# A change to a kernel

A Trainium2 kernel in raw Bass. Each change is traced through the code before it is run; then its result is given, and at the end why.

## The inputs

From the reference program:

~~~python
kernel_name = 'mk_gnn_preln_d4_gnn_r32_a97d9e'
~~~

The reference program's inputs, by name, type and shape:

~~~text
x: float32 [50000, 128]
src: int32 [50000]
dst: int32 [50000]
edge_attr_128: float32 [50000, 128]
edge_attr_32: float32 [50000, 32]
edge_type_8: int32 [50000]
L0_gnn_W1: float32 [256, 128]
L0_gnn_b1: float32 [128]
L0_gnn_W2: float32 [128, 128]
L0_gnn_b2: float32 [128]
L1_gnn_Wk: float32 [128, 128]
L1_gnn_bk: float32 [128]
L1_gnn_Wv: float32 [128, 128]
L1_gnn_bv: float32 [128]
L1_gnn_Wo: float32 [128, 128]
L1_gnn_bo: float32 [128]
L1_gnn_bn1_g: float32 [128]
L1_gnn_bn1_b: float32 [128]
L1_gnn_W1: float32 [256, 128]
L1_gnn_b1: float32 [256]
L1_gnn_W2: float32 [128, 256]
L1_gnn_b2: float32 [128]
L1_gnn_bn2_g: float32 [128]
L1_gnn_bn2_b: float32 [128]
L2_gnn_W_node: float32 [128, 128]
L2_gnn_W_center_node: float32 [128, 128]
L2_gnn_W_concat_node: float32 [256, 128]
L2_gnn_W_edge: float32 [32, 128]
L2_gnn_ln_weight: float32 [128]
L2_gnn_ln_bias: float32 [128]
L3_gnn_weight: float32 [8, 128, 128]
L3_gnn_bias: float32 [128]
~~~

## The kernel

This version passes the check below. Parts that the changes do not touch are left out, as marked.

~~~python
from contextlib import ExitStack
import numpy as np
import concourse.bass as bass
from concourse import mybir
ALU = mybir.AluOpType
ACT = mybir.ActivationFunctionType
F32 = mybir.dt.float32
BF16 = mybir.dt.bfloat16
I32 = mybir.dt.int32
P = 128
D = 128
TILES = 4
ROWS = TILES * P
# ... lines 14 to 16 left out
EDGE_DIM = 32
EPS = 1e-5
SLOPE = (1.0 / 8.0 + 1.0 / 3.0) / 2.0
# ... lines 20 to 25 stand in the diff
ENDING = 2
def steps_of(rows):
    s = rows // ROWS + 1
    return max(PEEL + UNROLL, -(-(s - ENDING) // UNROLL) * UNROLL) + ENDING
class Sizes:
    def __init__(self, nodes, edges):
        self.nodes = nodes
        self.steps = steps_of(max(nodes, edges))
        self.rows = self.steps * ROWS
def run_steps(eng, body, steps, lag):
    for i in range(PEEL):
        body(i, i % UNROLL)
    with eng.Fori(PEEL, steps - ENDING - UNROLL + 1, UNROLL) as i:
        for u in range(UNROLL):
            body(i + u, u)
    for i in range(steps - ENDING, steps + lag):
        body(i, i % UNROLL)
def live(j, steps):
    return not isinstance(j, int) or 0 <= j < steps
def begun(j):
    return not isinstance(j, int) or j >= 0
def moved(j, u, dmas=1):
    return (j - u % SLOTS) * (16 * dmas // SLOTS) + 16 * dmas
def all_moved(steps, u, dmas=1):
    return len(range(u, steps, SLOTS)) * 16 * dmas
def at(slots, u):
    return slots[u % len(slots)]
def rows_of(table, i):
    return table.rearrange("(s p t) d -> s p (t d)", p=P, t=TILES)[bass.ds(i, 1), :, :].rearrange(
        "s p c -> (s p) c")
# ... lines 56 to 66 left out
def flat(tile):
    return tile[:, :, :].rearrange("p t c -> p (t c)")
def spread(cols, n):
    return cols.unsqueeze(2).broadcast_to([cols.shape[0], cols.shape[1], n])
class Phase:
# ... lines 72 to 75 left out
    def slots(self, n, name, shape, dt=F32):
        return [self.sb(f"{name}{u}", shape, dt) for u in range(n)]
# ... lines 78 to 81 left out
    def sem(self, name):
        self.sems.append(self.nc.alloc_semaphore(f"{self.name}_{name}"))
        return self.sems[-1]
    def dma_sems(self, name, n=SLOTS):
        return [self.sem(f"{name}{u}") for u in range(n)]
    def loaded(self, name, shape, dt=F32):
        return self.slots(4, name, shape, dt), self.dma_sems(name + "_in")
    def made(self, name, shape, n=2, dt=F32):
        return self.slots(n, name, shape, dt), self.sem(name + "_ready")
# ... lines 91 to 97 left out
class Norm:
# ... lines 99 to 106 left out
    def moments_of(self, dve, x, i, u):
# ... lines 108 to 113 left out
        dve.sem_inc(self.turn, 1)
# ... lines 115 to 123 left out
    def scale_of(self, dve, i, u, used, weight=None):
# ... lines 125 to 135 left out
        dve.scalar_tensor_tensor(at(self.shift, u)[:, :], at(self.moments, u)[:, :, 0], -1.0, at(self.rstd, u)[:, :],
                                 ALU.mult, ALU.mult).then_inc(self.shift_done, 1)
# ... lines 138 to 147 left out
        self.ident = tile("ident", [D, D])
# ... lines 149 to 178 left out
        self.ln_w_rep = tile("ln_w_rep", [P, TILES, D])
        self.ln_b_rep = tile("ln_b_rep", [P, TILES, D])
        self.place = tile("place", [P, TILES])
        self.dump_row = tile("dump_row", [P, TILES])
        self.place_row = tile("place_row", [P, ROWS])
# ... lines 184 to 199 left out
def prepare(nc, size, a, scratch, out, k):
    S = size.steps
    with Phase(nc, "prep") as ph:
# ... lines 203 to 221 left out
        zero = ph.sb("zero", [P, TILES * MEAN_COLS])
# ... lines 223 to 245 left out
        block = ph.ctx.enter_context(nc.Block())
        @block.sync
        def _(sp):
# ... lines 249 to 265 left out
            for tile, src in ((k.b2_rep, a["L0_b2"]), (k.ln_w_rep, a["L2_ln_w"]), (k.ln_b_rep, a["L2_ln_b"])):
# ... lines 267 to 274 left out
        def _(act):
            act.wait_ge(lists_in, 5 * 16)
            act.wait_ge(weights_in, 16 * (21 + 4 * TILES))
# ... lines 278 to 284 stand in the diff
        @block.gpsimd
        def _(pool):
            pool.memset(zero[:, :], 0.0).then_inc(zero_ready, 1)
            pool.memset(k.ident[:, :], 0.0).then_inc(consts, 1)
            pool.wait_ge(consts, 1)
            pool.affine_select(out=k.ident[:, :], in_=k.ident[:, :], compare_op=ALU.not_equal, fill=1.0, base=0,
                               pattern=[[-1, P]], channel_multiplier=1).then_inc(consts, 1)
            pool.memset(k.ones32[:, :], 1.0).then_inc(consts, 1)
            pool.memset(k.ones_row[:, :], 1.0).then_inc(consts, 1)
            pool.memset(k.eps[:, :], EPS).then_inc(consts, 1)
            pool.iota(offset_i[:, :, :], [[-HEAD_DIM, HEADS], [0, HEAD_DIM]], base=0, channel_multiplier=1
                      ).then_inc(consts, 1)
            pool.iota(place_i[:, :], [[P, TILES]], base=1, channel_multiplier=1).then_inc(consts, 1)
            pool.iota(place_row_i[:, :], [[1, ROWS]], base=1, channel_multiplier=0).then_inc(consts, 1)
            pool.iota(edge_i[:, :], [[1, ROWS]], base=0, channel_multiplier=ROWS).then_inc(consts, 1)
        @block.tensor
        def _(pe):
            pe.wait_ge(consts, 9)
            for n in range(2):
                pe.wait_ge(rel_sums_ready, 2 * n + 1)
                pe.transpose(ps_a[0:32, 1, 0:S], totals[:, n, :], k.ident[0:S, 0:S]).then_inc(flipped, 1)
                if n == 1:
                    pe.transpose(ps_a[0:32, 2, 0:S], totals[:, 2, :], k.ident[0:S, 0:S]).then_inc(flipped, 1)
                pe.wait_ge(rel_sums_ready, 2 * n + 2)
                if n == 0:
                    pe.transpose(ps_b[0:S, 0, 0:32], carried[:, 0, 0:S], k.ident[0:32, 0:32]).then_inc(flipped, 1)
                else:
                    pe.transpose(ps_b[0:S, 1, 0:32], carried[:, 1, 0:S], k.ident[0:32, 0:32]).then_inc(flipped, 1)
                    pe.transpose(ps_b[0:S, 2, 0:32], carried[:, 2, 1:S + 1], k.ident[0:32, 0:32]).then_inc(flipped, 1)
# ... lines 314 to 323 left out
        def _(dve):
# ... lines 325 to 357 left out
            dve.sem_inc(rel_sums_ready, 1)
# ... lines 359 to 362 left out
            dve.sem_inc(rel_sums_ready, 1)
# ... lines 364 to 376 left out
            dve.sem_inc(rel_sums_ready, 1)
# ... lines 378 to 384 left out
            dve.sem_inc(rel_sums_ready, 1)
# ... lines 386 to 388 left out
            for r in range(RELS):
                done(dve.tensor_scalar(work[:, :], starts[:, r, :], carry[:, 1, r:r + 1], -FAR, ALU.max, ALU.add))
                done(dve.scalar_tensor_tensor(work2[:, :], ends[:, r, :], carry[:, 2, r:r + 1], work[:, :],
                                              ALU.min, ALU.subtract))
                done(dve.scalar_tensor_tensor(work2[:, :], raw[:, 3, :], float(r), work2[:, :], ALU.is_equal,
                                              ALU.mult))
                done(dve.tensor_tensor(inv_rel[:, :], inv_rel[:, :], work2[:, :], ALU.add))
            done(dve.reciprocal(inv_rel[:, :], inv_rel[:, :]))
            done(dve.tensor_scalar(inv_deg[:, :], inv_deg[:, :], carry[:, 1, RELS:RELS + 1], None, ALU.max))
            dve.tensor_scalar(first_at[:, :], inv_deg[:, :], 1.0, None, ALU.add)
            done(dve.scalar_tensor_tensor(inv_deg[:, :], edge_at[:, :], 1.0, inv_deg[:, :], ALU.add, ALU.subtract))
            done(dve.reciprocal(inv_deg[:, :], inv_deg[:, :]))
            dve.sem_inc(rel_sums_ready, 1)
# ... lines 402 to 409 left out
            dve.tensor_tensor(k.w2_plus_one[:, :], w2[:, :], k.ident[:, :], ALU.add)
            dve.sem_inc(tables_done, 1)
def gather(pool, tile, table, idx, col, sem):
    for t in range(TILES):
        pool.indirect_dma_start(out=tile[:, t, :], out_offset=None, in_=table,
                                in_offset=bass.IndirectOffsetOnAxis(ap=idx[:, col + t:col + t + 1], axis=0)
                                ).then_inc(sem, 16)
def scatter(pool, table, tile, idx, bound, sem):
    for t in range(TILES):
# ... lines 419 to 426 stand in the diff
    S = size.steps
    with Phase(nc, "e0") as ph:
        idx, idx_in = ph.loaded("idx", [P, 2 * TILES], I32)
        edge, edge_in = ph.loaded("edge", [D, ROWS])
        col, col_in = ph.loaded("col", [1, 2, ROWS], BF16)
        row, row_in = ph.loaded("row", [P, 4 * TILES], I32)
        x, x_in = ph.loaded("x", [P, TILES, D])
        h, h_ready = ph.made("h", [P, TILES, D])
        ht, ht_ready = ph.made("ht", [D, TILES, P])
        msg, msg_ready = ph.made("msg", [D, ROWS])
        run, run_ready = ph.made("run", [D, ROWS])
        res, res_ready = ph.made("res", [P, TILES, MEAN_COLS], 4)
        edge32, edge32_in = ph.loaded("edge32", [EDGE_DIM, ROWS])
        gate, gate_ready = ph.made("gate", [P, TILES, D], 4)
        gate_done, gate_out = ph.sem("gate_done"), ph.dma_sems("gate_out")
        zero, zero_ready = ph.sb("zero", [P, ROWS]), ph.sem("zero_ready")
        zeroed = ph.dma_sems("zeroed")
        scattered = ph.dma_sems("scattered")
        pool_turn = ph.sem("pool_turn")
# ... lines 446 to 449 left out
        block = ph.ctx.enter_context(nc.Block())
        @block.sync
        def _(sp):
            def body(i, u):
                if live(i, S):
                    if begun(i - 4):
                        sp.wait_ge(at(x_in, u), moved(i - 4, u, TILES))
                    sp.dma_start(at(idx, u)[:, :], idx_of(a, i)).then_inc(at(idx_in, u), 16)
# ... lines 458 to 471 left out
                if live(i, S):
                    sp.dma_start(rows_of(scratch["at_first"], i), zero[:, :]).then_inc(at(zeroed, u), 16)
            sp.wait_ge(zero_ready, 1)
            run_steps(sp, body, S, 1)
            for u in range(SLOTS):
                sp.wait_ge(zeroed[u], all_moved(S, u))
        @block.gpsimd
        def _(pool):
            def body(i, u):
                if live(i, S):
                    pool.wait_ge(at(idx_in, u), moved(i, u))
                    if begun(i - 4):
                        pool.wait_ge(h_ready, i - 3)
                    pool.sem_inc(pool_turn, 1)
                    gather(pool, at(x, u), a["x"], at(idx, u), 0, at(x_in, u))
                j = i - 4
                if live(j, S):
                    pool.wait_ge(res_ready, j + 1)
                    pool.sem_inc(pool_turn, 1)
                    scatter(pool, scratch["mean"], at(res, u), at(row, u), size.rows - 1, at(scattered, u))
            run_steps(pool, body, S, 4)
            for u in range(SLOTS):
                pool.wait_ge(scattered[u], all_moved(S, u, TILES))
        @block.vector
        def _(dve):
            dve.memset(zero[:, :], 0.0).then_inc(zero_ready, 1)
            def body(i, u):
# ... lines 499 to 514 left out
                if live(j, S):
# ... lines 516 to 522 left out
                    dve.tensor_tensor_scan(at(run, u - 1)[:, :], flat(at(ps_k, u - 1)), at(msg, u - 1)[:, :], before,
                                           ALU.mult, ALU.add).then_inc(run_ready, 1)
            run_steps(dve, body, S, 2)
        @block.scalar
        def _(act):
            def body(i, u):
                j = i - 1
                if live(j, S):
                    act.wait_ge(gate_ready, j + 1)
                    act.dma_start(rows_of(scratch["gate"], j), flat(at(gate, u - 1))).then_inc(at(gate_out, u - 1), 16)
# ... lines 533 to 551 left out
            for u in range(SLOTS):
                act.wait_ge(gate_out[u], all_moved(S, u))
# ... lines 554 to 594 left out
def mean_nodes(nc, size, a, scratch, k):
    S = size.steps
    with Phase(nc, "n0") as ph:
# ... lines 598 to 607 left out
        zero, zero_ready, zeroed = ph.sb("zero", [P, ROWS]), ph.sem("zero_ready"), ph.sem("zeroed")
        pool_turn = ph.sem("pool_turn")
        norm = Norm(ph, "norm")
        block = ph.ctx.enter_context(nc.Block())
        @block.sync
        def _(sp):
            def body(i, u):
                if live(i, S):
                    if begun(i - 4):
                        sp.wait_ge(biased_ready, i - 3)
                    sp.dma_start(flat(at(mean, u)), rows_of(scratch["mean"], i)).then_inc(at(mean_in, u), 16)
                    if begun(i - 4):
                        sp.wait_ge(x1_ready, i - 3)
                    sp.dma_start(flat(at(x, u)), rows_of(a["x"], i)).then_inc(at(x_in, u), 16)
            run_steps(sp, body, S, 0)
        @block.gpsimd
        def _(pool):
            def body(i, u):
                j = i - 1
                if live(j, S):
                    pool.wait_ge(first_edge_ready, j + 1)
                    pool.wait_ge(h1_ready, j + 1)
                    pool.sem_inc(pool_turn, 1)
                    scatter(pool, scratch["at_first"], at(h1, u - 1), at(first_edge, u - 1), size.rows - 1,
                            at(scattered, u - 1))
            run_steps(pool, body, S, 1)
            for u in range(SLOTS):
                pool.wait_ge(scattered[u], all_moved(S, u, TILES))
        @block.vector
        def _(dve):
            dve.memset(zero[:, :], 0.0).then_inc(zero_ready, 1)
            def body(i, u):
                if live(i, S):
# ... lines 641 to 651 left out
                    dve.scalar_tensor_tensor(at(first_edge, u)[:, :], place, -1.0, at(absent, u)[:, :], ALU.add,
                                             ALU.add).then_inc(first_edge_ready, 1)
# ... lines 654 to 657 left out
                if live(i, S):
# ... lines 659 to 661 left out
                    dve.scalar_tensor_tensor(at(leaky, u)[:, :, :], at(biased, u)[:, :, :], SLOPE,
                                             at(biased, u)[:, :, :], ALU.mult, ALU.max).then_inc(leaky_ready, 1)
# ... lines 664 to 675 left out
        def _(act):
            def body(i, u):
                j = i - 1
                if live(j, S):
# ... lines 680 to 685 left out
                    act.dma_start(rows_of(scratch["x1"], j), flat(at(x1, u - 1))).then_inc(at(x1_out, u - 1), 16)
                if live(i, S):
                    norm.std_of(act, k, i, u)
                if live(i - 2, S):
                    act.wait_ge(h1_ready, i - 1)
                    act.dma_start(rows_of(scratch["h1"], i - 2), flat(at(h1, u - 2))).then_inc(at(h1_out, u - 2), 16)
                    act.dma_start(rows_of(scratch["att"], i - 2), zero[:, :]).then_inc(zeroed, 16)
            act.wait_ge(zero_ready, 1)
            run_steps(act, body, S, 2)
            for u in range(SLOTS):
                act.wait_ge(x1_out[u], all_moved(S, u))
                act.wait_ge(h1_out[u], all_moved(S, u))
            act.wait_ge(zeroed, 16 * S)
def attention_edges(nc, size, a, scratch, k):
    S = size.steps
    with Phase(nc, "e1") as ph:
        idx, idx_in = ph.loaded("idx", [P, 2 * TILES], I32)
# ... lines 703 to 723 left out
        res, res_ready = ph.made("res", [P, TILES, D], 4)
        zero, zero_ready = ph.sb("zero", [P, ROWS]), ph.sem("zero_ready")
# ... lines 726 to 728 left out
        pool_turn, top_carried = ph.sem("pool_turn"), ph.sem("top_carried")
# ... lines 730 to 732 left out
        ps_hs, ps_hd, ps_k, ps_v, ps_r, ps_f, ps_s = (ph.ps(n) for n in ("hs", "hd", "k", "v", "r", "f", "s"))
        ps_d = ph.ps("d")
        block = ph.ctx.enter_context(nc.Block())
        @block.sync
        def _(sp):
            def body(i, u):
                if live(i, S):
# ... lines 740 to 743 left out
                    if begun(i - 4):
                        sp.wait_ge(at(hs_in, u), moved(i - 4, u, TILES))
                    sp.dma_start(at(idx, u)[:, :], idx_of(a, i)).then_inc(at(idx_in, u), 16)
# ... lines 747 to 753 stand in the diff
                    if begun(j - 4):
                        sp.wait_ge(at(scattered, u - 3), moved(j - 4, u - 3, TILES))
                    sp.dma_start(at(row, u - 3)[:, :], row_values_of(scratch, j)).then_inc(at(row_in, u - 3), 16)
            sp.wait_ge(zero_ready, 1)
            run_steps(sp, body, S, 3)
            for u in range(SLOTS):
                sp.wait_ge(zeroed[u], all_moved(S, u))
        @block.gpsimd
        def _(pool):
            def body(i, u):
                if live(i, S):
                    pool.wait_ge(at(idx_in, u), moved(i, u))
                    if begun(i - 4):
                        pool.wait_ge(hs_turned, i - 3)
                    pool.sem_inc(pool_turn, 1)
                    gather(pool, at(hs, u), scratch["h1"], at(idx, u), 0, at(hs_in, u))
                j = i - 5
                if live(j, S):
                    pool.wait_ge(at(row_in, u - 5), moved(j, u - 5))
                    pool.wait_ge(res_ready, j + 1)
                    pool.sem_inc(pool_turn, 1)
                    scatter(pool, scratch["att"], at(res, u - 5), at(row, u - 5), size.rows - 1, at(scattered, u - 5))
            run_steps(pool, body, S, 5)
            for u in range(SLOTS):
                pool.wait_ge(scattered[u], all_moved(S, u, TILES))
        @block.vector
        def _(dve):
            dve.memset(zero[:, :], 0.0).then_inc(zero_ready, 1)
            dve.memset(minus_low[:, :], -LOW).then_inc(minus_low_ready, 1)
            dve.memset(top[0][:, 0:1], 0.0).then_inc(top_carried, 1)
            def body(i, u):
# ... lines 785 to 794 left out
                if live(j, S):
# ... lines 796 to 806 left out
                    dve.tensor_tensor(at(pv, u)[:, :], at(v, u - 2)[:, :], e[:, 0, :], ALU.mult).then_inc(pv_ready, 1)
# ... lines 808 to 856 left out
                if live(i, S):
# ... lines 858 to 861 left out
                    dve.scalar_tensor_tensor(at(kq, u)[:, :], flat(ps_k), k.bk[:, :], at(hdt, u)[:, :], ALU.add,
                                             ALU.mult).then_inc(kq_ready, 1)
            run_steps(dve, body, S, 3)
        @block.scalar
        def _(act):
            act.wait_ge(minus_low_ready, 1)
            def body(i, u):
# ... lines 869 to 889 left out
                if live(j, S):
# ... lines 891 to 893 left out
                    act.activation(at(res, u - 4)[:, :, :], ps_r[:, :, :], ACT.Copy).then_inc(res_ready, 1)
# ... lines 895 to 973 left out
def attention_nodes(nc, size, scratch, k):
    S = size.steps
    with Phase(nc, "n1") as ph:
# ... lines 977 to 983 left out
        block = ph.ctx.enter_context(nc.Block())
        @block.sync
        def _(sp):
            def body(i, u):
                if live(i, S):
                    if begun(i - 4):
                        sp.wait_ge(total_ready, i - 3)
                    sp.dma_start(flat(at(h1, u)), rows_of(scratch["h1"], i)).then_inc(at(h1_in, u), 16)
                    sp.dma_start(flat(at(att, u)), rows_of(scratch["att"], i)).then_inc(at(att_in, u), 16)
            run_steps(sp, body, S, 0)
        @block.vector
        def _(dve):
            def body(i, u):
                if live(i, S):
                    dve.wait_ge(at(h1_in, u), moved(i, u))
                    dve.wait_ge(at(att_in, u), moved(i, u))
                    if begun(i - 2):
                        dve.wait_ge(turned, i - 1)
                    dve.tensor_tensor(at(total, u)[:, :, :], at(h1, u)[:, :, :], at(att, u)[:, :, :], ALU.add
                                      ).then_inc(total_ready, 1)
                j = i - 1
                if live(j, S):
                    cols = valid_columns(size, at(tt, u - 1), j)
                    if cols is not None:
                        dve.wait_ge(tt_ready, j + 1)
                        dve.bn_stats(k.bn_stats1[:, bass.ds(j, 1), :].rearrange("p a c -> p (a c)"), cols
                                     ).then_inc(stats_done, 1)
            run_steps(dve, body, S, 1)
        @block.tensor
        def _(pe):
            def body(i, u):
                if live(i, S):
                    pe.wait_ge(total_ready, i + 1)
                    if begun(i - 2):
                        pe.wait_ge(tt_ready, i - 1)
                    for t in range(TILES):
                        ins = pe.transpose(at(ps_t, u)[:, t, :], at(total, u)[:, t, :], k.ident[:, :])
                    ins.then_inc(turned, 1)
            run_steps(pe, body, S, 0)
        @block.scalar
        def _(act):
            def body(i, u):
                if live(i, S):
                    act.wait_ge(turned, i + 1)
                    if begun(i - 4):
                        act.wait_ge(at(tt_out, u), moved(i - 4, u))
                    if begun(i - 4):
                        act.wait_ge(stats_done, i - 3)
                    act.activation(at(tt, u)[:, :, :], at(ps_t, u)[:, :, :], ACT.Identity, bias=k.bo[:, :]
                                   ).then_inc(tt_ready, 1)
                j = i - 1
                if live(j, S):
                    act.wait_ge(tt_ready, j + 1)
                    act.dma_start(cols_of(scratch["tt"], j), flat(at(tt, u - 1))).then_inc(at(tt_out, u - 1), 16)
            run_steps(act, body, S, 1)
            for u in range(SLOTS):
                act.wait_ge(tt_out[u], all_moved(S, u))
class BatchNorm:
# ... lines 1042 to 1046 left out
    def vector(self, dve):
# ... lines 1048 to 1054 left out
        dve.tensor_tensor(self.shift[:, :], self.mv[:, 0:1], self.scale[:, :], ALU.mult).then_inc(self.step, 1)
# ... lines 1056 to 1062 left out
def feed_forward(nc, size, scratch, k):
    S = size.steps
    with Phase(nc, "ff") as ph:
# ... lines 1066 to 1074 left out
        block = ph.ctx.enter_context(nc.Block())
        @block.sync
        def _(sp):
            def body(i, u):
                if live(i, S):
                    if begun(i - 4):
                        sp.wait_ge(hb_ready, i - 3)
                    sp.dma_start(at(tt, u)[:, :], cols_of(scratch["tt"], i)).then_inc(at(tt_in, u), 16)
                j = i - 4
                if live(j, S):
                    sp.wait_ge(ut_ready, j + 1)
                    sp.dma_start(cols_of(scratch["ut"], j), flat(at(ut, u))).then_inc(at(ut_out, u), 16)
            run_steps(sp, body, S, 4)
            for u in range(SLOTS):
                sp.wait_ge(ut_out[u], all_moved(S, u))
# ... lines 1090 to 1132 left out
        def _(dve):
            bn.vector(dve)
            def body(i, u):
                j = i - 2
                if live(j, S):
                    dve.wait_ge(down_done, j + 1)
                    if begun(j - 4):
                        dve.wait_ge(at(ut_out, u - 2), moved(j - 4, u - 2))
                    if begun(j - 4):
                        dve.wait_ge(stats_done, j - 3)
                    dve.scalar_tensor_tensor(at(ut, u - 2)[:, :, :], at(ps_u, u)[:, :, :], k.ff_b2[:, :],
                                             at(hb, u - 2)[:, :, :], ALU.add, ALU.add).then_inc(ut_ready, 1)
                    cols = valid_columns(size, at(ut, u - 2), j)
                    if cols is not None:
                        dve.wait_ge(ut_ready, j + 1)
                        dve.bn_stats(k.bn_stats2[:, bass.ds(j, 1), :].rearrange("p a c -> p (a c)"), cols
                                     ).then_inc(stats_done, 1)
            run_steps(dve, body, S, 2)
def second_norm_nodes(nc, size, scratch, k):
    S = size.steps
    with Phase(nc, "n3") as ph:
# ... lines 1154 to 1156 left out
        x2, x2_ready = ph.made("x2", [P, TILES, D], 4)
# ... lines 1158 to 1160 left out
        pool_turn = ph.sem("pool_turn")
# ... lines 1162 to 1168 left out
        block = ph.ctx.enter_context(nc.Block())
        @block.sync
        def _(sp):
            def body(i, u):
                if live(i, S):
                    if begun(i - 4):
                        sp.wait_ge(vt_ready, i - 3)
                    sp.dma_start(at(ut, u)[:, :], cols_of(scratch["ut"], i)).then_inc(at(ut_in, u), 16)
                    if begun(i - 4):
                        sp.wait_ge(x2_ready, i - 3)
                    sp.dma_start(flat(at(x1, u)), rows_of(scratch["x1"], i)).then_inc(at(x1_in, u), 16)
                j = i - 5
                if live(j, S):
                    sp.wait_ge(own_ready, j + 1)
                    sp.dma_start(rows_of(scratch["sum"][0:size.rows, :], j), flat(at(own, u - 5))
                                 ).then_inc(at(own_out, u - 5), 16)
            run_steps(sp, body, S, 5)
            for u in range(SLOTS):
                sp.wait_ge(own_out[u], all_moved(S, u))
        @block.gpsimd
        def _(pool):
            def body(i, u):
                j = i - 3
                if live(j, S):
                    pool.wait_ge(first_edge_ready, j + 1)
                    pool.wait_ge(h2_ready, j + 1)
                    pool.sem_inc(pool_turn, 1)
                    scatter(pool, scratch["at_first"], at(h2, u - 3), at(first_edge, u - 3), size.rows - 1,
                            at(scattered, u - 3))
            run_steps(pool, body, S, 3)
            for u in range(SLOTS):
                pool.wait_ge(scattered[u], all_moved(S, u, TILES))
        @block.scalar
        def _(act):
            bn.scalar(act, k)
            def body(i, u):
# ... lines 1205 to 1217 left out
                if live(j, S):
                    act.wait_ge(x2_ready, j + 1)
                    act.dma_start(rows_of(scratch["x2"], j), flat(at(x2, u - 2))).then_inc(at(x2_out, u - 2), 16)
# ... lines 1221 to 1224 left out
                    norm.apply(act, at(h2, u - 2), at(x2, u - 2), ACT.Relu, j, u - 2).then_inc(h2_ready, 1)
# ... lines 1226 to 1229 left out
            for u in range(SLOTS):
                act.wait_ge(x2_out[u], all_moved(S, u))
# ... lines 1232 to 1260 left out
        def _(dve):
            bn.vector(dve)
            def body(i, u):
# ... lines 1264 to 1266 left out
                if live(j, S):
# ... lines 1268 to 1273 left out
                    dve.tensor_tensor(at(x2, u - 1)[:, :, :], at(ps_v, u - 1)[:, :, :], at(x1, u - 1)[:, :, :],
                                      ALU.add).then_inc(x2_ready, 1)
# ... lines 1276 to 1281 left out
                    norm.moments_of(dve, at(x2, u - 1), j, u - 1)
# ... lines 1283 to 1289 left out
def gated_edges(nc, size, a, scratch, k):
    S = size.steps
    with Phase(nc, "e2") as ph:
        idx, idx_in = ph.loaded("idx", [P, 2 * TILES], I32)
        gate, gate_in = ph.loaded("gate", [P, TILES, D])
        keys, keys_in = ph.loaded("keys", [P, ROWS], I32)
        col, col_in = ph.loaded("col", [1, 2, ROWS], BF16)
        hd, hd_in = ph.loaded("hd", [P, TILES, D])
        keep, keep_ready = ph.made("keep", [D, ROWS])
# ... lines 1299 to 1306 stand in the diff
        shift, shift_ready = ph.made("shift", [P, TILES])
# ... lines 1308 to 1314 stand in the diff
        keep_spread = ph.sem("keep_spread")
        ps_s, ps_r = ph.banks("s"), ph.banks("r")
        ps_t, ps_f, ps_p = (ph.ps(n) for n in ("t", "f", "p"))
        block = ph.ctx.enter_context(nc.Block())
        @block.sync
        def _(sp):
            def body(i, u):
                if live(i, S):
# ... lines 1323 to 1331 left out
                    sp.dma_start(at(idx, u)[:, :], idx_of(a, i)).then_inc(at(idx_in, u), 16)
                    if begun(i - 4):
                        sp.wait_ge(msg_ready, i - 3)
                    sp.dma_start(flat(at(gate, u)), rows_of(scratch["gate"], i)).then_inc(at(gate_in, u), 16)
                    if begun(i - 4):
                        sp.wait_ge(same_ready, i - 3)
                    sp.dma_start(at(keys, u)[:, :], a["src_lin"][bass.ds(i, 1), :].rearrange(
# ... lines 1339 to 1341 left out
        def _(pool):
            def body(i, u):
                j = i - 4
# ... lines 1345 to 1358 stand in the diff
                j = i - 1
                if live(j, S):
                    dve.wait_ge(proj_done, j + 1)
# ... lines 1362 to 1364 left out
                    dve.tensor_tensor(at(msg, u - 1)[:, :, :], ps_p[:, :, :], at(gate, u - 1)[:, :, :], ALU.mult
                                      ).then_inc(msg_ready, 1)
                    dve.wait_ge(same_ready, j + 1)
                    if begun(j - 1):
# ... lines 1369 to 1375 stand in the diff
                                      ).then_inc(gap_ready, 1)
                if live(i, S):
                    dve.wait_ge(at(idx_in, u), moved(i, u))
                    if begun(i - 2):
                        dve.wait_ge(shift_ready, i - 1)
                    dve.tensor_copy(at(mine, u)[:, :], at(idx, u)[:, 0:TILES]).then_inc(mine_ready, 1)
# ... lines 1382 to 1388 left out
                    dve.tensor_tensor_scan(flat(at(hdt, u)), at(keep, u)[:, :], flat(ps_t), before, ALU.mult, ALU.add
# ... lines 1390 to 1394 left out
                if live(i, S):
                    dve.wait_ge(at(keys_in, u), moved(i, u))
                    dve.wait_ge(mine_ready, i + 1)
                    if begun(i - 4):
                        dve.wait_ge(sums_done, i - 3)
# ... lines 1400 to 1406 stand in the diff
                    dve.wait_ge(gap_ready, j + 1)
                    dve.wait_ge(chosen_ready, j + 1)
                    dve.tensor_tensor(at(shift, u - 1)[:, :], at(gap, u - 1)[:, :], at(chosen, u - 1)[:, :], ALU.mult
# ... lines 1410 to 1416 stand in the diff
        @block.scalar
        def _(act):
            def body(i, u):
# ... lines 1420 to 1422 left out
                        act.wait_ge(hdt_ready, i - 1)
                    act.activation(at(keep, u)[:, :], flat(ps_f), ACT.Copy).then_inc(keep_ready, 1)
                j = i - 3
# ... lines 1426 to 1432 stand in the diff
                    act.wait_ge(sums_done, j + 1)
                    if begun(j - 2):
                        act.wait_ge(out_done, j - 1)
                    act.activation(at(sums, u)[:, :, :], at(ps_s, u)[:, :, :], ACT.Copy).then_inc(sums_ready, 1)
            run_steps(act, body, S, 3)
        @block.tensor
        def _(pe):
            def body(i, u):
# ... lines 1441 to 1448 left out
                if live(i, S):
# ... lines 1450 to 1452 left out
                    for t in range(TILES):
                        ins = pe.transpose(ps_t[:, t, :], at(hd, u)[:, t, :], k.ident[:, :])
# ... lines 1455 to 1470 left out
                if live(j, S):
                    pe.wait_ge(msg_ready, j + 1)
                    pe.wait_ge(same_ready, j + 1)
# ... lines 1474 to 1488 stand in the diff
        xb, xb_ready = ph.made("xb", [P, TILES, D], 4)
        x3, x3_ready = ph.made("x3", [P, TILES, D], 4)
# ... lines 1491 to 1497 stand in the diff
        @block.sync
        def _(sp):
            def body(i, u):
# ... lines 1501 to 1533 stand in the diff
                j = i - 3
                if live(j, S):
                    pe.wait_ge(x3_ready, j + 1)
                    if begun(j - 2):
                        pe.wait_ge(base_ready, j - 1)
                    pe.matmul(flat(at(ps_b, u - 3)), k.ident[:, :], flat(at(x3, u - 3)), start=True, stop=False)
                    pe.matmul(flat(at(ps_b, u - 3)), k.ones32[:, :], flat(k.rel_b_row), start=False, stop=True
                              ).then_inc(base_done, 1)
# ... lines 1542 to 1551 stand in the diff
        def _(dve):
            def body(i, u):
                if live(i - 1, S):
                    norm.scale_of(dve, i - 1, u - 1, zn_ready)
# ... lines 1556 to 1563 stand in the diff
                        dve.wait_ge(at(x3_out, u - 2), moved(j - 4, u - 2))
                    if begun(j - 4):
                        dve.wait_ge(base_done, j - 3)
                    dve.tensor_tensor(at(x3, u - 2)[:, :, :], at(zw, u)[:, :, :], at(xb, u - 2)[:, :, :], ALU.add
                                      ).then_inc(x3_ready, 1)
            run_steps(dve, body, S, 2)
        @block.scalar
        def _(act):
            def body(i, u):
                if live(i - 1, S):
                    if begun(i - 3):
                        act.wait_ge(zw_ready, i - 2)
                    norm.apply(act, at(zn, u - 1), at(ps_z, u - 1), ACT.Identity, i - 1, u - 1).then_inc(zn_ready, 1)
                j = i - 3
                if live(j, S):
                    act.wait_ge(x3_ready, j + 1)
                    act.dma_start(rows_of(scratch["x3"], j), flat(at(x3, u - 3))).then_inc(at(x3_out, u - 3), 16)
# ... lines 1581 to 1589 left out
                if live(j, S):
                    act.wait_ge(base_ready, j + 1)
                    act.dma_start(rows_of(out[0:size.rows, :], j), flat(at(base, u - 5))
                                  ).then_inc(at(base_out, u - 5), 16)
            run_steps(act, body, S, 5)
            for u in range(SLOTS):
                act.wait_ge(x3_out[u], all_moved(S, u))
                act.wait_ge(base_out[u], all_moved(S, u))
def relation_edges(nc, size, a, scratch, out, k):
    S = size.steps
    with Phase(nc, "e3") as ph:
        idx, idx_in = ph.loaded("idx", [P, 2 * TILES], I32)
# ... lines 1602 to 1608 left out
        msg, msg_ready = ph.made("msg", [D, ROWS])
        run, run_ready = ph.made("run", [D, ROWS])
        res, res_ready = ph.made("res", [P, TILES, D], 4)
        target, target_ready = ph.made("target", [P, TILES], 4, I32)
        added = ph.dma_sems("added")
        pool_turn = ph.sem("pool_turn")
# ... lines 1615 to 1619 left out
        block = ph.ctx.enter_context(nc.Block())
        @block.sync
        def _(sp):
            def body(i, u):
                if live(i, S):
                    if begun(i - 4):
                        sp.wait_ge(at(xs_in, u), moved(i - 4, u, TILES))
                    sp.dma_start(at(idx, u)[:, :], idx_of(a, i)).then_inc(at(idx_in, u), 16)
# ... lines 1628 to 1640 left out
        def _(pool):
            def body(i, u):
                if live(i, S):
                    pool.wait_ge(at(idx_in, u), moved(i, u))
                    if begun(i - 4):
                        pool.wait_ge(part_ready, i - 3)
                    pool.sem_inc(pool_turn, 1)
                    gather(pool, at(xs, u), scratch["x3"], at(idx, u), 0, at(xs_in, u))
                j = i - 5
                if live(j, S):
                    pool.wait_ge(target_ready, j + 1)
                    pool.wait_ge(res_ready, j + 1)
# ... lines 1653 to 1659 stand in the diff
        @block.vector
        def _(dve):
            def body(i, u):
# ... lines 1663 to 1666 left out
                if live(j, S):
# ... lines 1668 to 1674 left out
                    dve.tensor_tensor_scan(at(run, u - 3)[:, :], flat(at(ps_k, u - 3)), at(msg, u - 3)[:, :], before,
                                           ALU.mult, ALU.add).then_inc(run_ready, 1)
                    dve.wait_ge(at(again_in, u - 3), moved(j, u - 3))
                    if begun(j - 4):
                        dve.wait_ge(at(added, u - 3), moved(j - 4, u - 3, TILES))
                    dve.tensor_tensor(at(target, u - 3)[:, :], at(again, u - 3)[:, 0:TILES], k.dump_row[:, :],
# ... lines 1681 to 1696 left out
        def _(act):
            def body(i, u):
                j = i - 3
                if live(j, S):
# ... lines 1701 to 1703 left out
                    act.activation(at(msg, u - 3)[:, :], flat(at(ps_m, u - 3)), ACT.Copy).then_inc(msg_ready, 1)
# ... lines 1705 to 1707 left out
                if live(j, S):
                    act.wait_ge(out_done, j + 1)
                    if begun(j - 4):
                        act.wait_ge(at(added, u), moved(j - 4, u, TILES))
                    act.activation(at(res, u)[:, :, :], at(ps_r, u)[:, :, :], ACT.Copy).then_inc(res_ready, 1)
# ... lines 1713 to 1764 left out
def kernel(**inputs):
# ... lines 1766 to 1769 left out
    size = Sizes(nodes, edges)
    S, R = size.steps, size.rows
# ... lines 1772 to 1775 left out
    before = np.concatenate([np.full(1, -1, i32), dst[:-1]])
# ... lines 1777 to 1781 left out
    arrays = {
        "x": padded(g["x"], R, 0),
        "edge128T": padded(g["edge_attr_128"], R, 0).T,
        "edge32T": padded(g["edge_attr_32"], R, 0).T,
        "idx": np.concatenate([by_place(src), by_place(dst)], axis=2).reshape(P, S * 2 * TILES),
# ... lines 1787 to 1803 left out
    out = nc.dram_tensor("out", (R + ROWS, D), F32, kind="ExternalOutput").ap()
    def table(name, shape, dt=F32):
        return nc.dram_tensor(f"{name}_table", shape, dt).ap()
    scratch = {n: table(n, (R, D)) for n in ("gate", "x1", "h1", "at_first", "x2", "x3")}
# ... lines 1808 to 1814 stand in the diff
    scratch["row_tab"] = table("row_tab", (P, S, 4 * TILES), I32)
    build(nc, size, a, out, scratch)
    r = run_bass_kernel_spmd(nc, [arrays], core_ids=[0])
    return r.results[0]["out"][:nodes]
~~~

## The check

Each version is built for the chip and then run in the instruction-level simulator with its race detector on. The run must end, and the outputs must be finite and agree with the reference within bounds. A version can fail by a data race, a semaphore race, a deadlock, NaN or inf, wrong values, a read of memory that it has not written, or a refusal by the build. The simulator fills memory that was never written with NaN and refuses most reads of bytes that still belong to an earlier tile. The race detector takes semaphore waits and drains, with what follows from them, as order. Queue order serves between TensorE's matmuls and transposes, except in the row-tile case below; on another engine it does not order a compute instruction's write after an earlier compute instruction's read, whatever the distance. It also counts as data races, when nothing orders them, two engines on one PSUM bank and 32-partition quadrant, reads included; two matmuls from different row tiles of one tiling mode into one bank and quadrant; and two Pool instructions in which different Q7 cores both read or both write the same 16 partitions, the cores being counted from each operand's start partition. A wait on an engine's compute instruction covers its earlier compute instructions. Most reads of SBUF or PSUM bytes last written under another tensor's name are refused, padding included.

## Change 1, to the kernel above

~~~diff
--- before.py
+++ after.py
@@ -20,6 +20,7 @@
 FAR = float(1 << 22)
 LOW = 1e30
 MEAN_COLS = D + 1
+HALF = ROWS // 2
 PEEL = 8
 UNROLL = 4
 SLOTS = 4
@@ -278,7 +279,7 @@
             act.wait_ge(zero_ready, 1)
             act.dma_start(scratch["mean"].rearrange("(p r) d -> p (r d)", p=P).rearrange("p (s c) -> p s c", s=S),
                          zero[:, :].unsqueeze(1).broadcast_to([P, S, TILES * MEAN_COLS])).then_inc(zeroed, 16)
-            for table in (scratch["sum"], scratch["sum_odd"], out):
+            for table in (scratch["sum"], scratch["sum_high"], out):
                 act.dma_start(table[size.rows:size.rows + ROWS, :].rearrange("(p r) d -> p (r d)", p=P),
                              zero[:, 0:ROWS]).then_inc(zeroed, 16)
             act.wait_ge(zeroed, 4 * 16)
@@ -419,8 +420,8 @@
         pool.indirect_dma_start(out=table, out_offset=bass.IndirectOffsetOnAxis(ap=idx[:, t:t + 1], axis=0),
                                 in_=tile[:, t, :], in_offset=None, bounds_check=bound,
                                 oob_is_err=False).then_inc(sem, 16)
-def add_rows(pool, table, tile, idx, sem):
-    for t in range(TILES):
+def add_rows(pool, table, tile, idx, parts, sem):
+    for t in parts:
         pool.indirect_dma_start(out=table, out_offset=bass.IndirectOffsetOnAxis(ap=idx[:, t:t + 1], axis=0),
                                 in_=tile[:, t, :], in_offset=None, compute_op=ALU.add).then_inc(sem, 16)
 def mean_edges(nc, size, a, scratch, k):
@@ -747,7 +748,7 @@
                     if begun(i - 4):
                         sp.wait_ge(keep_spread, i - 3)
                     sp.dma_start(flat(at(col, u)), col_values_of(scratch, i)).then_inc(at(col_in, u), 16)
-                    sp.dma_start(rows_of(scratch["sum_odd"][0:size.rows, :], i), zero[:, :]
+                    sp.dma_start(rows_of(scratch["sum_high"][0:size.rows, :], i), zero[:, :]
                                  ).then_inc(at(zeroed, u), 16)
                 j = i - 3
                 if live(j, S):
@@ -1299,8 +1300,8 @@
         mine, mine_ready = ph.made("mine", [P, TILES])
         hdt, hdt_ready = ph.made("hdt", [D, TILES, P])
         msg, msg_ready = ph.made("msg", [P, TILES, D])
-        same, same_ready = ph.made("same", [P, TILES, ROWS], 4)
-        spare = ph.slots(TILES, "spare", [P, ROWS])
+        same, same_ready = ph.made("same", [P, TILES, HALF], 4)
+        spare = ph.slots(TILES, "spare", [P, HALF])
         last_place, last_ready = ph.made("last_place", [P, TILES])
         chosen, chosen_ready = ph.made("chosen", [P, TILES])
         gap, gap_ready = ph.made("gap", [P, TILES])
@@ -1308,7 +1309,7 @@
         target, target_ready = ph.made("target", [P, TILES], 4, I32)
         sums, sums_ready = ph.made("sums", [D, TILES, P])
         res, res_ready = ph.made("res", [P, TILES, D], 4)
-        added = ph.dma_sems("added")
+        added_low, added_high = ph.dma_sems("added_low"), ph.dma_sems("added_high")
         pool_turn, dve_turn = ph.sem("pool_turn"), ph.sem("dve_turn")
         turned, proj_done = ph.sem("turned"), ph.sem("proj_done")
         sums_done, out_done = ph.sem("sums_done"), ph.sem("out_done")
@@ -1345,14 +1346,18 @@
                 if live(j, S):
                     pool.wait_ge(target_ready, j + 1)
                     pool.wait_ge(res_ready, j + 1)
-                    if begun(j - 2):
-                        pool.wait_ge(at(added, u - 6), moved(j - 2, u - 6, TILES))
+                    if begun(j - 1):
+                        pool.wait_ge(at(added_low, u - 5), moved(j - 1, u - 5, 2))
                     pool.sem_inc(pool_turn, 1)
-                    table = scratch["sum"] if u % 2 == 0 else scratch["sum_odd"]
-                    add_rows(pool, table, at(res, u), at(target, u), at(added, u))
+                    add_rows(pool, scratch["sum"], at(res, u), at(target, u), (0, 1), at(added_low, u))
+                    if begun(j - 1):
+                        pool.wait_ge(at(added_high, u - 5), moved(j - 1, u - 5, 2))
+                    pool.sem_inc(pool_turn, 1)
+                    add_rows(pool, scratch["sum_high"], at(res, u), at(target, u), (2, 3), at(added_high, u))
             run_steps(pool, body, S, 4)
             for u in range(SLOTS):
-                pool.wait_ge(added[u], all_moved(S, u, TILES))
+                pool.wait_ge(added_low[u], all_moved(S, u, 2))
+                pool.wait_ge(added_high[u], all_moved(S, u, 2))
         @block.vector
         def _(dve):
             def body(i, u):
@@ -1369,7 +1374,8 @@
                         dve.wait_ge(last_ready, j)
                     dve.sem_inc(dve_turn, 1)
                     for t in range(TILES):
-                        ins = dve.tensor_tensor_reduce(spare[t][:, :], at(same, u - 1)[:, t, :], k.place_row[:, :],
+                        half = slice(t // 2 * HALF, (t // 2 + 1) * HALF)
+                        ins = dve.tensor_tensor_reduce(spare[t][:, :], at(same, u - 1)[:, t, :], k.place_row[:, half],
                                                        1.0, 0.0, ALU.mult, ALU.max, at(last_place, u - 1)[:, t:t + 1])
                     ins.then_inc(last_ready, 1)
                     dve.tensor_tensor(at(gap, u - 1)[:, :], at(mine, u - 1)[:, :], k.dump_row[:, :], ALU.subtract
@@ -1400,7 +1406,8 @@
                     if begun(i - 4):
                         dve.wait_ge(last_ready, i - 3)
                     for t in range(TILES):
-                        ins = dve.tensor_scalar(at(same, u)[:, t, :], at(keys, u)[:, :], at(mine, u)[:, t:t + 1],
+                        half = slice(t // 2 * HALF, (t // 2 + 1) * HALF)
+                        ins = dve.tensor_scalar(at(same, u)[:, t, :], at(keys, u)[:, half], at(mine, u)[:, t:t + 1],
                                                 None, ALU.is_equal)
                     ins.then_inc(same_ready, 1)
                 if live(j, S):
@@ -1410,7 +1417,8 @@
                                       ).then_inc(shift_ready, 1)
                     dve.wait_ge(shift_ready, j + 1)
                     if begun(j - 4):
-                        dve.wait_ge(at(added, u - 1), moved(j - 4, u - 1, TILES))
+                        dve.wait_ge(at(added_low, u - 1), moved(j - 4, u - 1, 2))
+                        dve.wait_ge(at(added_high, u - 1), moved(j - 4, u - 1, 2))
                     dve.tensor_tensor(at(target, u - 1)[:, :], at(shift, u - 1)[:, :], k.dump_row[:, :], ALU.add
                                       ).then_inc(target_ready, 1)
             run_steps(dve, body, S, 1)
@@ -1426,7 +1434,8 @@
                 if live(j, S):
                     act.wait_ge(out_done, j + 1)
                     if begun(j - 4):
-                        act.wait_ge(at(added, u - 3), moved(j - 4, u - 3, TILES))
+                        act.wait_ge(at(added_low, u - 3), moved(j - 4, u - 3, 2))
+                        act.wait_ge(at(added_high, u - 3), moved(j - 4, u - 3, 2))
                     act.activation(at(res, u - 3)[:, :, :], at(ps_r, u - 3)[:, :, :], ACT.Copy).then_inc(res_ready, 1)
                 j = i - 2
                 if live(j, S):
@@ -1474,15 +1483,16 @@
                     if begun(j - 2):
                         pe.wait_ge(sums_ready, j - 1)
                     for t in range(TILES):
-                        ins = pe.matmul(flat(at(ps_s, u)), at(msg, u)[:, t, :], at(same, u - 2)[:, t, :],
-                                        start=(t == 0), stop=(t == TILES - 1))
+                        half = slice(t // 2 * HALF, (t // 2 + 1) * HALF)
+                        ins = pe.matmul(flat(at(ps_s, u))[:, half], at(msg, u)[:, t, :], at(same, u - 2)[:, t, :],
+                                        start=(t % 2 == 0), stop=(t % 2 == 1))
                     ins.then_inc(sums_done, 1)
             run_steps(pe, body, S, 3)
 def gated_nodes(nc, size, scratch, out, k):
     S = size.steps
     with Phase(nc, "n4") as ph:
-        even, even_in = ph.loaded("even", [P, TILES, D])
-        odd, odd_in = ph.loaded("odd", [P, TILES, D])
+        low, low_in = ph.loaded("low", [P, TILES, D])
+        high, high_in = ph.loaded("high", [P, TILES, D])
         x2, x2_in = ph.loaded("x2", [P, TILES, D])
         zn, zn_ready = ph.made("zn", [P, TILES, D])
         zw, zw_ready = ph.made("zw", [P, TILES, D])
@@ -1491,7 +1501,6 @@
         base, base_ready = ph.made("base", [P, TILES, D], 4)
         x3_out, base_out = ph.dma_sems("x3_out"), ph.dma_sems("base_out")
         z_done, base_done = ph.sem("z_done"), ph.sem("base_done")
-        pool_turn = ph.sem("pool_turn")
         norm = Norm(ph, "norm")
         ps_z, ps_b = ph.banks("z"), ph.banks("b")
         block = ph.ctx.enter_context(nc.Block())
@@ -1501,33 +1510,14 @@
                 if live(i, S):
                     if begun(i - 4):
                         sp.wait_ge(z_done, i - 3)
-                    sp.dma_start(flat(at(even, u)), rows_of(scratch["sum"][0:size.rows, :], i)
-                                 ).then_inc(at(even_in, u), 16)
-                    sp.dma_start(flat(at(odd, u)), rows_of(scratch["sum_odd"][0:size.rows, :], i)
-                                 ).then_inc(at(odd_in, u), 16)
+                    sp.dma_start(flat(at(low, u)), rows_of(scratch["sum"][0:size.rows, :], i)
+                                 ).then_inc(at(low_in, u), 16)
+                    sp.dma_start(flat(at(high, u)), rows_of(scratch["sum_high"][0:size.rows, :], i)
+                                 ).then_inc(at(high_in, u), 16)
                     if begun(i - 4):
                         sp.wait_ge(xb_ready, i - 3)
                     sp.dma_start(flat(at(x2, u)), rows_of(scratch["x2"], i)).then_inc(at(x2_in, u), 16)
             run_steps(sp, body, S, 0)
-        @block.gpsimd
-        def _(pool):
-            def body(i, u):
-                if live(i, S):
-                    pool.wait_ge(at(x2_in, u), moved(i, u))
-                    if begun(i - 4):
-                        pool.wait_ge(x3_ready, i - 3)
-                    pool.sem_inc(pool_turn, 1)
-                    pool.tensor_tensor(at(xb, u)[:, :, :], at(x2, u)[:, :, :], k.ln_b_rep[:, :, :], ALU.add
-                                       ).then_inc(xb_ready, 1)
-                j = i - 1
-                if live(j, S):
-                    pool.wait_ge(zn_ready, j + 1)
-                    if begun(j - 2):
-                        pool.wait_ge(x3_ready, j - 1)
-                    pool.sem_inc(pool_turn, 1)
-                    pool.tensor_tensor(at(zw, u - 1)[:, :, :], at(zn, u - 1)[:, :, :], k.ln_w_rep[:, :, :], ALU.mult
-                                       ).then_inc(zw_ready, 1)
-            run_steps(pool, body, S, 1)
         @block.tensor
         def _(pe):
             def body(i, u):
@@ -1542,10 +1532,10 @@
                 if live(i, S):
                     if begun(i - 2):
                         pe.wait_ge(zn_ready, i - 1)
-                    pe.wait_ge(at(even_in, u), moved(i, u))
-                    pe.matmul(flat(at(ps_z, u)), k.ident[:, :], flat(at(even, u)), start=True, stop=False)
-                    pe.wait_ge(at(odd_in, u), moved(i, u))
-                    pe.matmul(flat(at(ps_z, u)), k.ident[:, :], flat(at(odd, u)), start=False, stop=True
+                    pe.wait_ge(at(low_in, u), moved(i, u))
+                    pe.matmul(flat(at(ps_z, u)), k.ident[:, :], flat(at(low, u)), start=True, stop=False)
+                    pe.wait_ge(at(high_in, u), moved(i, u))
+                    pe.matmul(flat(at(ps_z, u)), k.ident[:, :], flat(at(high, u)), start=False, stop=True
                               ).then_inc(z_done, 1)
             run_steps(pe, body, S, 3)
         @block.vector
@@ -1556,8 +1546,18 @@
                 if live(i, S):
                     dve.wait_ge(z_done, i + 1)
                     norm.moments_of(dve, at(ps_z, u), i, u)
+                    dve.wait_ge(at(x2_in, u), moved(i, u))
+                    if begun(i - 4):
+                        dve.wait_ge(x3_ready, i - 3)
+                    dve.tensor_tensor(at(xb, u)[:, :, :], at(x2, u)[:, :, :], k.ln_b_rep[:, :, :], ALU.add
+                                      ).then_inc(xb_ready, 1)
                 j = i - 2
                 if live(j, S):
+                    dve.wait_ge(zn_ready, j + 1)
+                    if begun(j - 2):
+                        dve.wait_ge(x3_ready, j - 1)
+                    dve.tensor_tensor(at(zw, u)[:, :, :], at(zn, u)[:, :, :], k.ln_w_rep[:, :, :], ALU.mult
+                                      ).then_inc(zw_ready, 1)
                     dve.wait_ge(zw_ready, j + 1)
                     dve.wait_ge(xb_ready, j + 1)
                     if begun(j - 4):
@@ -1653,7 +1653,7 @@
                     if begun(j - 1):
                         pool.wait_ge(at(added, u - 6), moved(j - 1, u - 6, TILES))
                     pool.sem_inc(pool_turn, 1)
-                    add_rows(pool, out, at(res, u - 5), at(target, u - 5), at(added, u - 5))
+                    add_rows(pool, out, at(res, u - 5), at(target, u - 5), range(TILES), at(added, u - 5))
             run_steps(pool, body, S, 5)
             for u in range(SLOTS):
                 pool.wait_ge(added[u], all_moved(S, u, TILES))
@@ -1808,7 +1808,7 @@
     scratch["mean"] = table("mean", (R, MEAN_COLS))
     scratch["att"] = table("att", (R, D))
     scratch["sum"] = table("sum", (R + ROWS, D))
-    scratch["sum_odd"] = table("sum_odd", (R + ROWS, D))
+    scratch["sum_high"] = table("sum_high", (R + ROWS, D))
     scratch["tt"] = table("tt", (D, R))
     scratch["ut"] = table("ut", (D, R))
     scratch["col_tab"] = table("col_tab", (S, 2, ROWS), BF16)
~~~

### Trace

1. The hunks, in order. HALF = 256 is added. Prep zeroes the tail of `sum_high` in place of `sum_odd`. `add_rows` gains `parts`. The e1 zeroing goes to `sum_high`. In e2, `same` and `spare` become 256 wide, `added` splits into `added_low` and `added_high`, Pool issues two pairs with two waits, and DVE slices `place_row` and `keys` by half. The DVE and ACT slot waits double, and PE writes two column halves of one `ps_s` bank. In n4, `even`/`odd` become `low`/`high`, the gpsimd block and `pool_turn` go, and DVE computes `xb` and `zw`. In e3, `range(TILES)` is passed. The kernel renames the table.

2. Indices of the halves. For t=0,1 `half` is 0:256; for t=2,3 it is `slice(256, 512)`. `same[:, t, :]` is [128, 256], as is `keys[:, half]`, so the `is_equal` shapes match. `place_row` comes from an iota with base 1, so its upper slice holds 257..512. `place` uses step P and base 1, so tile 2 holds 257..384 and tile 3 holds 385..512. The greatest matching place within a half is therefore on the same scale as the edge's own place. The comparison that fills `chosen` is in left-out lines; the operands it needs keep their meaning.

3. Are targets unique within a DMA pair? One edge per key is last in each half, and only it gets `mine`; every other edge gets its own dump row, as `gap * chosen + dump_row` shows. A key present in both halves gives two chosen edges, one in tiles 0,1 and one in tiles 2,3. These go to different tables, `scratch["sum"]` with `(0, 1)` and `scratch["sum_high"]` with `(2, 3)`. So no row is named twice among accumulates in flight in one step.

4. Are accumulates of successive steps ordered? The Trainium skill's DMA page says that an accumulate reads its destination and writes it later, with nothing holding the bytes, and says to wait for the earlier DMA's semaphore. Before, steps j and j-1 went to different tables, and the wait was on j-2. Now both go to the same table, so j-1 must be awaited. Trip i=5, u=1: j=1, slot index u-5=-4, which is 0 mod 4; `moved(0, -4, 2)` = (0-0)*8+32 = 32. Step 0 posted 2*16 on `added_low[0]`. Trip i=8, u=0: j=4, slot -5 mod 4 = 3, `moved(3, -5, 2)` = 32, right for step 3. Trip i=13, u=1: j=9, slot 0, `moved(8, ...)` = 8*8+32 = 96, the third use of slot 0 (steps 0, 4, 8). The high wait is the same and stands before the high pair. Order between steps holds in each table.

5. Can a different set of increments meet one of these waits? Slot s gets 32 per use, and its next use comes only after `target_ready` and `res_ready` for that step. DVE sends the first after waiting for both `moved(j - 4, u - 1, 2)` values, and ACT the second after the same pair with u-3. Pool itself passed the full count one step after the previous use. No two uses of one slot overlap, so only the intended 32 can meet a threshold. The closing waits use `all_moved(S, u, 2)` for both sets.

6. Are `res` and `target` safe from reuse? Both halves of the DMAs read them, and each rewriting engine waits for both semaphores at j-4, which is the previous user of a four-slot buffer. Waiting on `added_low` alone would not have been enough; both are there.

7. PSUM in e2. `ps_s` holds [D, 4, 128] fp32, one 2048-byte bank. The order is t=0 start into columns 0:256, t=1 accumulate, t=2 start into 256:512, t=3 accumulate. Does the second start damage the low half? The Trainium skill's PSUM page states that `first_mm` clears bits, not data, over the whole bank. The low group has already ended with t=1 (`stop=(t % 2 == 1)`), so nothing adds to it again and its data remain. t=2 overwrites and sets its bits, and t=3 adds. If the groups had been interleaved the low sum would be lost, but they are sequential. `sums_done` is on the t=3 matmul, and matmuls complete in program order, so ACT reads all 512 columns after all four.

8. Do the sums mean the right thing? Column r of the low half adds msg of tiles 0,1 where the key equals that of r, and likewise for the high half. n4 adds both tables through two identity matmuls, start then stop, giving own + low + high. `sum` gets its start values in n3, and `sum_high` gets zeros in e1 over rows 0..R and in prep for the last 512 rows. `for table in (sum, sum_high, out)` plus `mean` makes the four counted by `4 * 16`. The names are created by `scratch["sum_high"]` at R + ROWS.

9. Space and semaphores in e2: `same` shrinks from 4*8192 to 4*4096 bytes per partition and `spare` also halves; four semaphores are added. n4 swaps names at equal size. Nothing grows in SBUF.

10. n4 DVE order, with slots. `zw` has two slots: j=i-2, so `at(zw, u)` and `at(zn, u)` have parity i = parity j. ACT writes zn(i-1) at u-1, the same mapping. `xb` is written at u, step i, and read at u-2, step i-2, of four slots. At i=6: xb(6) into slot 2, earlier read by x3(2); the line `dve.wait_ge(x3_ready, i - 3)` asks for 3, meaning x3(2), issued in body 4. zw(4) into slot 0, earlier read by x3(2); the wait `j - 1` = 3. Both overwrites are ordered by a semaphore, not by queue order.

11. Read-after-write: x3(4) waits `zw_ready` 5 and `xb_ready` 5, both now incremented by DVE earlier in its own queue. zw(4) waits `zn_ready` 5. xb waits `x2_in`, and SP waits `xb_ready` before reloading x2. Waits left on the removed block: ACT on `zw_ready`, SP on `xb_ready`, DVE on both; each still has exactly one increment per step.

12. Does moving these to DVE make a cycle? DVE body i waits zn(i-2). ACT makes that in body i-1, needing scale_of(i-2) from the start of DVE body i-1 and zw(i-4) from DVE body i-2. DVE body i also waits z(i): PE body i first needs x3(i-3), from DVE body i-1, and `zn_ready` i-1, that is zn(i-2), again ACT body i-1. ACT's earlier x3 DMA in body i-1 needs x3(i-4), from DVE body i-2. All dependencies point to earlier bodies. ACT lines 1581-1589 are left out; they keep their place relative to DVE's unchanged moments and scale calls.

13. Ends of the loop in n4: DVE lag 2 gives bodies S and S+1, which make zw(S-2), x3(S-2), then zw(S-1), x3(S-1). ACT's zn(S-1) in body S needs `zw_ready` S-1, meaning zw(S-2), which DVE makes in body S after scale_of(S-1). zn(S-2) came in ACT body S-1, so DVE does not stall.

14. Operand legality: the two moved operations are fp32 `tensor_tensor` with all operands in SBUF from partition 0, legal on DVE. `ln_w_rep` and `ln_b_rep` are loaded in prep. `ps_z` is touched as before. `add_rows` with `range(TILES)` in e3 issues four DMAs, matching `moved(..., TILES)`.

15. Weighing. No fault was met in the printed lines. The riskiest new access is the accumulate of step j into the table that step j-1 also writes; `pool.wait_ge(at(added_low, u - 5), moved(j - 1, u - 5, 2))` and its high twin close it. Next is the second start in one bank, closed by sequential groups. The version is expected to pass.

Verdict before the run: it passes the check (chance of passing: 91 in 100).

### Result

The version passed the check. It also gave the right result on a Trainium2 chip.

## Why change 1 passed

A near version deadlocked:

~~~text
DeadlockException: Deadlock detected!
simulate(): machine quiescent with 15 timeline(s) still parked — deadlock:
  Core 0: DVE waits for an instruction of its own.
  The program has branches, so an instruction said to be still to come may never run.
  Core 0: DVE is stuck at I-9980 (TensorTensor, kernel.py:1552): n4_x3_ready (Sem115) is 0 and must be >= 1. DVE I-9985 (TensorTensor, kernel.py:1567) would add 1, but comes 3 instructions after this wait, on the same engine; 13 more instructions would add to it.
[cut]
~~~

From that version to this one:

~~~diff
--- before.py
+++ after.py
@@ -1548,6 +1548,6 @@
                     norm.moments_of(dve, at(ps_z, u), i, u)
                     dve.wait_ge(at(x2_in, u), moved(i, u))
-                    if begun(i - 2):
-                        dve.wait_ge(x3_ready, i - 1)
+                    if begun(i - 4):
+                        dve.wait_ge(x3_ready, i - 3)
                     dve.tensor_tensor(at(xb, u)[:, :, :], at(x2, u)[:, :, :], k.ln_b_rep[:, :, :], ALU.add
                                       ).then_inc(xb_ready, 1)
~~~

The easiest place to break was n4, where `xb`, `zw` and `x3` are now all made on the vector engine. A wait there on `x3_ready` can be met only by an `x3` issued in an earlier body, because the queue is strict FIFO (Trainium skill, PSUM page).

Body i makes `xb(i)` first and `x3(i-2)` last. `xb` has four slots, so `xb(i)` overwrites the bytes that `x3(i-4)` read. `if begun(i - 4): dve.wait_ge(x3_ready, i - 3)` asks for `x3(i-4)`, made in body i-2: late enough for the slot and early enough for the queue.

The near version waited for `i - 1`, so for `x3(i-2)`, which stands later in the same body. At i=2 the count is 0 and the wait asks for 1. The message names this: `n4_x3_ready` "is 0 and must be >= 1", and DVE I-9985 would add 1 "but comes 3 instructions after this wait, on the same engine". In the kernel before the change the same `i - 3` wait stood on Pool, apart from the queue that makes `x3`.

The `zw` wait, `x3_ready` at j-1, needs `x3(i-4)` too and fits its two slots. That the near version would hang on a chip follows from the FIFO rule; not run.

The trace in hindsight. The forecast was right. Step 10 decided it: it put `x3(2)` in body 4 for the `xb` wait at i=6.

Step 13 is false in "needs `zw_ready` S-1, meaning zw(S-2)": `act.wait_ge(zw_ready, i - 2)` at i=S asks for S-2, so zw(S-3), made in vector body S-1. Step 12 is false in "ACT's earlier x3 DMA in body i-1 needs x3(i-4)": that DMA stands after `norm.apply` in its body; the one before zn(i-2) is in body i-2 and needs x3(i-5). Neither alters the finding.

Steps 2 and 3 rested on the left-out `chosen` lines, step 12 on left-out ACT lines; the pass settles those doubts for the simulator, and the chip result was right.

To carry over. When work moves onto the engine that increments a semaphore it waits on, check for each such wait that the needed increment is issued earlier in that engine's queue, and that the count still covers the last reader of the reused slot.
